# A change to a kernel

A Trainium2 kernel in raw Bass for eight cores. Each change is traced through the code before it is run; then its result is given, and at the end why.

## The inputs

From the reference program:

~~~python
kernel_name = 'mk_flamingo_gated_d1_seqx_r8_f29c62'
~~~

The reference program's inputs, by name, type and shape, before any split over the cores:

~~~text
x: float32 [16, 128, 128]
ctx_1024: float32 [16, 77, 128]
g_xattn: float32 [1]
g_ffn: float32 [1]
L0_xattn_Wq: float32 [128, 128]
L0_xattn_Wkv: float32 [128, 256]
L0_xattn_Wproj: float32 [128, 128]
L0_xattn_q_gamma: float32 [8]
L0_xattn_k_gamma: float32 [8]
L0_ffn_Wg: float32 [128, 8]
L0_ffn_bg: float32 [8]
L0_ffn_W1: float32 [8, 128, 512]
L0_ffn_b1: float32 [8, 512]
L0_ffn_W3: float32 [8, 128, 512]
L0_ffn_b3: float32 [8, 512]
L0_ffn_W2: float32 [8, 512, 128]
L0_ffn_b2: float32 [8, 128]
~~~

## The kernel

This version passes the check below. Parts that the changes do not touch are left out, as marked.

~~~python
import numpy as np
import concourse.bass as bass
from concourse import mybir
from concourse.alu_op_type import AluOpType as ALU
from contextlib import ExitStack
CORES = 8
BATCHES = 16
NB = BATCHES // CORES
P = 128
D = 128
T = NB * P
HEADS = 16
HD = D // HEADS
KEYS = 77
KP = KEYS + 1
FF = 512
EXPERTS = 8
FB = FF // P
UNITS = EXPERTS * FB
EW = 3 * FF
SLOT = 32
ROWG = P // SLOT
BLK = HEADS // ROWG
VPITCH = SLOT + HD
NK = NB * KEYS
LN_EPS, RMS_EPS, TOP_EPS = 1e-5, 1e-6, 1e-6
PAIRS = UNITS // 2
EP = FB // 2
LAG = 3
FFB = 4
NCH = 3
A_COLS = dict(wkv=2 * D, ctxT=NB * KP, wq=D, xT=T)
B_COLS = dict(gq=HD, gk=HD, bg=EXPERTS, iota=EXPERTS, wg=EXPERTS, b1=UNITS, b3=UNITS, b2=D,
              wp=D)
def places(cols):
    at, start = {}, 0
    for name, width in cols.items():
        at[name] = slice(start, start + width)
        start += width
    return at, start
A_AT, A_W = places(A_COLS)
B_AT, B_W = places(B_COLS)
XT_AT, WP_AT = A_AT["xT"].start, B_AT["wp"].start
SPLIT = EXPERTS - 2
POOL_FIRST = [(3, 0), (2, 2), (3, 1), (3, 2), (4, 0)]
POOL_LO = {2: [(4, 1), (4, 2)], 3: [(5, 0)], 4: [(5, 1)], 5: [(5, 2)], 6: [(6, 0)], 7: [(6, 1)], 8: [(6, 2)], 9: [(7, 0)],
           10: [(7, 1)], 11: [(7, 2)]}
HB, LEAD = 4, 2
WARM = dict(x2=2)
HOLD = dict(start=(2 * P,) * 3, norm=(4 * P, 4 * P, 2 * P))
FIRST_STEPS, STEPS = 6, 3
EARLY_CASTS = 2
LOADS = [(1, 0), (1, 1), (0, 0), (0, 1), (0, 2), (1, 2)] + [(e, k) for e in range(2, EXPERTS) for k in range(NCH)]
AHEAD = 3
ADDED = (6, 7, 9, 11, 13, 15)
def piece(k):
    return slice(k * FF, (k + 1) * FF)
def slot(e):
    return (e - 1) % SPLIT
def split_part(e, k):
    return slice(2 * FF, 2 * FF + 2 * P) if (e, k) == (EXPERTS - 1, 2) else piece(k)
def build(nc, in_a, in_b, in_g, in_w, c_rows, out):
    f32, f32r, u32 = mybir.dt.float32, mybir.dt.float32r, mybir.dt.uint32
    ACT, AX = mybir.ActivationFunctionType, mybir.AxisListType
    with ExitStack() as stack:
        def sb(name, shape, dt=f32):
            return stack.enter_context(nc.sbuf_tensor(name, shape, dt))
        def sem(name):
            return stack.enter_context(nc.semaphore(name))
        a_sb, b_sb = sb("a_sb", [P, A_W]), sb("b_sb", [P, WP_AT])
        xT, wq, wkv = (a_sb[:, A_AT[n]] for n in ("xT", "wq", "wkv"))
# ... lines 72 to 79 left out
        w_raw = sb("w_raw", [P, EXPERTS, EW])
        w_hi, w_lo = sb("w_hi", [P, SPLIT, EW], f32r), sb("w_lo", [P, SPLIT, EW], f32r)
        ident_sb = sb("ident_sb", [P, P])
        ident = ident_sb[:, :]
        mean_w, eps_w = sb("mean_w", [P, P]), sb("eps_w", [P, P])
        center, head_w = sb("center", [P, P]), sb("head_w", [P, P])
        filler = sb("filler", [P, 4 * P], f32r)
# ... lines 87 to 100 left out
        rden, oT = sb("rden", [P, NB, P]), sb("oT", [P, NB, P])
        wpg, wpc, wsum, wmean = sb("wpg", [P, D]), sb("wpc", [P, D]), sb("wsum", [P, 1]), sb("wmean", [P, 1])
# ... lines 103 to 105 left out
        x2 = sb("x2", [P, NB, P])
# ... lines 107 to 110 left out
        cw = sb("cw", [P, NB, EXPERTS])
        cT = sb("cT", [EXPERTS, T])
        cbc, hf = wide[:, 0:EXPERTS // 2, :].rearrange("p g (k t) -> p (g k) t", k=2), wide[:, EXPERTS // 2:EXPERTS // 2 + FFB, :]
        hh, hl = sb("hh", [P, HB, 2 * T], f32r), sb("hl", [P, HB, 2 * T], f32r)
        q_blk = sb("q_blk", [P, NB, BLK, P])
        yt, acc = early[:, 0:2, :, :].rearrange("p e b t -> p e (b t)"), early[:, 2, :, :].rearrange("p b t -> p (b t)")
        bank = [stack.enter_context(nc.psum_tensor(f"bank{i}", [P, 512], f32)) for i in range(8)]
        cm_ps, xc_ps, q_ps, k_ps = bank[0][:, 0:D], bank[7][:, 0:T], [bank[1][:, 0:P], bank[2][:, 0:P]], bank[3][:, 0:NK]
        msq_ps, msk_ps, v_ps = [bank[4][:, 0:P], bank[5][:, 0:P]], bank[6][:, 0:NK], bank[0][0:KEYS, 0:T]
        max_ps = [[bank[3], bank[6], bank[4], bank[7]], [bank[5], bank[3], bank[6], bank[2]]]
        mT_ps = [bank[2][:, 0:P], bank[0][:, 0:P]]
        score = [[bank[1], bank[0], bank[4], bank[7]], [bank[5], bank[3], bank[6], bank[2]]]
        o_ps = [bank[1][:, 0:P], bank[4][:, 0:P]]
        den_ps = [bank[1][:, P:2 * P], bank[5][:, 0:P]]
        c_eps, c_ps = [bank[7][:, 0:D + 1], bank[2][:, 0:D + 1]], [bank[7][:, 0:D], bank[2][:, 0:D]]
        x2T_ps = [bank[6][:, 0:P], bank[7][:, 0:P]]
        lg_ps = bank[2][:, 0:NB * EXPERTS]
        ex, cw1 = (bank[3][:, T + 16 * i:T + 16 * (i + 1)].rearrange("p (b e) -> p b e", b=NB) for i in range(2))
        topf, topv = (bank[3][:, T + 32 + 4 * i:T + 36 + 4 * i].rearrange("p (b k) -> p b k", b=NB) for i in range(2))
        rt = bank[3][:, T + 40:T + 40 + NB]
        cT_ps, acc_ps = bank[7][0:EXPERTS, T:2 * T], bank[3][:, 0:T]
        up = [(bank[0], bank[1])[(t - (t > 2)) % 2] for t in range(PAIRS)]
        gate = [(bank[4], bank[5], bank[2])[t % 3] for t in range(PAIRS)]
        up[2] = bank[7]
        y_ps = [bank[6 + e % 2][:, 0:T] for e in range(EXPERTS)]
        a_in, xT_in, b_in, wp_in, g_in, out_done = (
            sem(n) for n in ("a_in", "xT_in", "b_in", "wp_in", "g_in", "out_done"))
        w_in = [[sem(f"w_in{e}_{k}") for k in range(NCH)] for e in range(EXPERTS)]
# ... lines 139 to 157 left out
        score_full, probs_done = sem("score_full"), sem("probs_done")
        den_full, o_full, rden_done, oT_done = (sem(n) for n in ("den_full", "o_full", "rden_done", "oT_done"))
        wpg_done, wpc_done = sem("wpg_done"), sem("wpc_done")
        c_full, csum_done, rx_done, xn_done, x2T_full, x2_done = (
            sem(n) for n in ("c_full", "csum_done", "rx_done", "xn_done", "x2T_full", "x2_done"))
        x2h_done, x2l_done, lg_full, lg_done, ex_done, route_step = (
            sem(n) for n in ("x2h_done", "x2l_done", "lg_full", "lg_done", "ex_done", "route_step"))
        cT_full, cT_done, base_full = (sem(n) for n in ("cT_full", "cT_done", "base_full"))
        up_full, gate_full, silu_done, h_done, hh_done, hl_done, down_done = (
            sem(n) for n in ("up_full", "gate_full", "silu_done", "h_done", "hh_done", "hl_done", "down_done"))
        y_read, acc_done, out_ready = (sem(n) for n in ("y_read", "acc_done", "out_ready"))
        rows_out = sem("rows_out")
        c_in = [sem(f"c_in{e}") for e in range(EXPERTS)]
        ROUTED = 11
        block = stack.enter_context(nc.Block())
        def nth(b, j):
            return b * ROWG + j
        def rows(r):
            return slice(SLOT * r, SLOT * (r + 1))
        def half(h):
            return slice(2 * SLOT * h, 2 * SLOT * (h + 1))
        def cols(i):
            return slice(P * i, P * (i + 1))
        def on_vector(t):
            return EP <= t < PAIRS - 1 and (t % 2 == 1 or t == PAIRS - 2)
        def by_unit(t):
            return t < EP + LEAD
        def before(t):
            return t - 3 if t in (3, 4) else t - 2
        @block.sync
        def _(sp):
            sp.dma_start(a_sb[:, 0:XT_AT], in_a[:, 0:XT_AT]).then_inc(a_in, 16)
            sp.dma_start(a_sb[:, XT_AT:A_W], in_a[:, XT_AT:A_W]).then_inc(xT_in, 16)
            sp.dma_start(b_sb[:, :], in_b[:, 0:WP_AT]).then_inc(b_in, 16)
            for i in range(BLK):
                sp.dma_start(wp_sb[rows(i), :], in_b[:, WP_AT:B_W].rearrange("(r i d) c -> i r d c", r=ROWG, i=BLK)[i]
                             ).then_inc(wp_in, 16)
            for n, (e, k) in enumerate(LOADS):
                if n >= AHEAD:
                    ahead_e, ahead_k = LOADS[n - AHEAD]
                    sp.wait_ge(w_in[ahead_e][ahead_k], 16)
                sp.dma_start(w_raw[:, e, piece(k)], in_w[e, :, piece(k)]).then_inc(w_in[e][k], 16)
            sp.wait_ge(cT_done, 1)
            sp.dma_start(c_rows, cT[:, :]).then_inc(rows_out, 16)
            sp.wait_ge(rows_out, 16)
            for e in range(EXPERTS):
                if e >= 2:
                    sp.wait_ge(c_in[e - 2], 16)
                sp.dma_start(cbc[:, e, :], c_rows[e:e + 1, :].to_broadcast([P, T])).then_inc(c_in[e], 16)
            sp.wait_ge(out_ready, NB)
            sp.dma_start(out, acc[:, :]).then_inc(out_done, 16)
            sp.wait_ge(out_done, 16)
        @block.gpsimd
        def _(pool):
            def split_lo(e, k):
                if e == 1 and k > 0:
                    pool.wait_ge(hi1_done, k)
                else:
                    pool.wait_ge(hi_done[e], k + 1)
                s = split_part(e, k)
                nc.gpsimd.tensor_tensor(w_lo[:, slot(e), s], w_raw[:, e, s], w_hi[:, slot(e), s].bitcast(f32),
                                        ALU.subtract).then_inc(lo_done[e], 1)
            nc.gpsimd.memset(ident, 1.0).then_inc(one_done, 1)
            pool.wait_ge(one_done, 1)
            nc.gpsimd.affine_select(ident, ident, [[-1, P]], ALU.is_equal, 0.0, base=0, channel_multiplier=1).then_inc(id_done, 1)
            nc.gpsimd.memset(neg_half[:, :], -0.5).then_inc(half_done, 1)
            nc.gpsimd.memset(m_t[:, :, :], 0.0).then_inc(mt_init, 1)
            nc.gpsimd.memset(va[:, :, :, :], 0.0).then_inc(pool_init, 1)
            nc.gpsimd.memset(ones[:, :], 0.0).then_inc(pool_init, 1)
            pool.wait_ge(pool_init, 2)
            nc.gpsimd.memset(ones[:, :].rearrange("p (i s) -> p i s", i=BLK)[:, :, 0:HD], 1.0).then_inc(pool_init, 1)
            pool.wait_ge(ky_done, 1)
            nc.gpsimd.tensor_tensor(kt[:, :], ky[:, :], ky[:, :], ALU.mult).then_inc(kt_done, 1)
            for b in range(NB):
                pool.wait_ge(qy_done, b + 1)
                nc.gpsimd.tensor_tensor(qt[:, b, :], qy[:, b, :], qy[:, b, :], ALU.mult).then_inc(qt_done, 1)
            pool.wait_ge(kbd_done, 1)
            nc.gpsimd.tensor_tensor(kbd[:, 1, :, :], kn[:, KEYS:NK].unsqueeze(1).to_broadcast([P, BLK, KEYS]),
                                    of_row[:, :].unsqueeze(2).to_broadcast([P, BLK, KEYS]), ALU.mult).then_inc(kbd1_done, 1)
            for k in range(NCH):
                split_lo(1, k)
            pool.wait_ge(half_done, 1)
            for b in range(NB):
                pool.wait_ge(csum_done, b + 1)
                nc.gpsimd.tensor_tensor(rx[:, b:b + 1], csum[:, b:b + 1], neg_half[:, :], ALU.pow).then_inc(rx_done, 1)
            for k in range(2):
                split_lo(2, k)
            for e, k in POOL_FIRST:
                split_lo(e, k)
            for t in range(EP, PAIRS - 1):
                if not on_vector(t):
                    if t >= HB + EP:
                        pool.wait_ge(down_done, t - HB + 1)
                    units = 1 if by_unit(t) else 2
                    for k in range(0, 2, units):
                        pool.wait_ge(hh_done, 2 * (t - EP) + k + units)
                        s = slice(k * T, (k + units) * T)
                        nc.gpsimd.tensor_tensor(hl[:, t % HB, s], hf[:, t % FFB, s], hh[:, t % HB, s].bitcast(f32),
                                                ALU.subtract).then_inc(hl_done, units)
                for e, k in POOL_LO.get(t, []):
                    split_lo(e, k)
        @block.scalar
        def _(act):
# ... lines 261 to 265 left out
            def split_hi(e, k):
                act.wait_ge(w_in[e][k], 16)
                if e > SPLIT:
                    act.wait_ge(down_done, EP * (e - SPLIT + 1))
                s = split_part(e, k)
                nc.scalar.copy(w_hi[:, slot(e), s], w_raw[:, e, s]).then_inc(hi_done[e], 1)
            act.wait_ge(k_full, 1)
            nc.scalar.activation(ksq[:, :], k_ps, ACT.Square).then_inc(ksq_done, 1)
# ... lines 274 to 293 left out
            for b in range(NB):
                nc.scalar.copy(va[:, b, :, :].rearrange("p i (r s) -> p r i s", r=ROWG)[:, :, :, 0:HD],
                               v_ps[:, cols(b)].rearrange("p (r i d) -> p r i d", r=ROWG, i=BLK)).then_inc(v_done, 1)
            act.wait_ge(row_done, 1)
            def spread(b):
                act.wait_ge(qS_done, b + 1)
                for i in range(BLK):
                    nc.scalar.activation(q_blk[:, b, i, :], qS[:, b, :], ACT.Copy, scale=of_row[:, i:i + 1]).then_inc(qb_done[b], 1)
            def prob(b, r):
                act.wait_ge(score_full, nth(b, r) + 1)
                nc.scalar.activation(probs[:, b, r, :], score[b][r][0:KEYS, :], ACT.Exp).then_inc(probs_done, 1)
            def max_rows(h):
                act.wait_ge(mT_full, h + 1)
                nc.scalar.copy(mS[half(h), 0, :], mT_ps[0][half(h), :]).then_inc(mS_done, 1)
# ... lines 308 to 317 left out
            def square(b):
                act.wait_ge(c_full, b + 1)
                nc.scalar.activation(csq[:, b, :], c_eps[b], ACT.Square, accum_out=csum[:, b:b + 1]).then_inc(csum_done, 1)
            def x2_high(b):
                act.wait_ge(x2_done, b + 1)
                nc.scalar.copy(x2h[:, cols(b)], x2[:, b, :]).then_inc(x2h_done, 1)
            square(0)
            split_hi(2, 0)
# ... lines 326 to 335 left out
            def silu(t):
                act.wait_ge(up_full, t + 1)
                if FFB <= t < FFB + EP:
                    act.wait_ge(down_done, t - FFB + 1)
                elif t >= FFB:
                    if on_vector(t - FFB):
                        act.wait_ge(h_done, 2 * (t - FFB) + 2)
                    else:
                        act.wait_ge(hl_done, t - FFB - EP + 2)
                for k in range(2):
                    nc.scalar.activation(hf[:, t % FFB, k * T:(k + 1) * T], up[t][:, k * T:(k + 1) * T], ACT.Silu,
                                         bias=b1[:, 2 * t + k:2 * t + k + 1]).then_inc(silu_done, 1)
            def high(t):
                if t >= HB + EP:
                    act.wait_ge(down_done, t - HB + 1)
                units = 1 if by_unit(t) and not on_vector(t) else 2
                for k in range(0, 2, units):
                    act.wait_ge(h_done, 2 * t + k + units)
                    s = slice(k * T, (k + units) * T)
                    nc.scalar.copy(hh[:, t % HB, s], gate[t][:, s] if on_vector(t) else hf[:, t % FFB, s]
                                   ).then_inc(hh_done, units)
            late = [(e, k) for e in range(3, EXPERTS) for k in range(NCH)][1:]
            for t in range(PAIRS):
# ... lines 359 to 366 left out
                if t == 2:
                    act.wait_ge(cT_full, 1)
                    nc.scalar.copy(cT[:, :], cT_ps).then_inc(cT_done, 1)
        @block.vector
        def _(dve):
            ve = nc.vector
            steps = [0]
            def link(ins):
                steps[0] += 1
                ins.then_inc(dve_step, 1)
                dve.wait_ge(dve_step, steps[0])
            def hold():
                return ve.memset(pad[:, :], 0.0)
            ve.memset(filler[:, :].bitcast(f32), 1.0).then_inc(init, 1)
            ve.memset(mean_w[:, :], 1.0 / D).then_inc(init, 1)
            ve.memset(eps_w[:, :], RMS_EPS / D)
# ... lines 383 to 386 left out
            link(ve.tensor_reduce(of_head[:, :], ident.rearrange("p (h d) -> p h d", d=HD), AX.X, ALU.add))
            ve.tensor_scalar(center[:, :], ident, 1.0 / D, None, ALU.subtract).then_inc(center_done, 1)
            ve.tensor_scalar(head_w[:, :].rearrange("p (h d) -> p h d", d=HD),
                             of_head[:, :].unsqueeze(2).to_broadcast([P, HEADS, HD]), 1.0 / HD, None,
                             ALU.mult).then_inc(head_done, 1)
            ve.tensor_reduce(of_row[:, :], of_head[:, :].rearrange("p (r i) -> p i r", i=BLK), AX.X,
                             ALU.add).then_inc(row_done, 1)
            ve.tensor_reduce(pick[:, :], ident.rearrange("p (r s) -> p s r", r=ROWG)[:, 0:BLK, :], AX.X,
                             ALU.max).then_inc(pick_done, 1)
# ... lines 396 to 405 left out
            dve.wait_ge(wp_in, 16 * BLK)
            ve.tensor_scalar(wpg[:, :], wp, gates[:, 0:1], None, ALU.mult).then_inc(wpg_done, 1)
            dve.wait_ge(wpg_done, 1)
            link(ve.tensor_reduce(wsum[:, :], wpg[:, :], AX.X, ALU.add))
            link(ve.tensor_scalar(wmean[:, :], wsum[:, :], 1.0 / D, None, ALU.mult))
            ve.tensor_scalar(wpc[:, :], wpg[:, :], wmean[:, 0:1], None, ALU.subtract).then_inc(wpc_done, 1)
            def scale_q(b):
                dve.wait_ge(qy_done, b + 1)
                ve.scalar_tensor_tensor(out=qg[:, b, :], in0=q_ps[b], scalar=-0.5, in1=qy[:, b, :],
                                        op0=ALU.mult, op1=ALU.mult).then_inc(qg_done, 1)
            def refine_q(b):
                dve.wait_ge(qt_done, b + 1)
                ve.scalar_tensor_tensor(out=msq_ps[b], in0=msq_ps[b], scalar=RMS_EPS * LN_EPS, in1=qt[:, b, :],
                                        op0=ALU.add, op1=ALU.mult).then_inc(qu_done, 1)
            def finish_q(b):
                dve.wait_ge(qg_done, b + 1)
                dve.wait_ge(qu_done, b + 1)
                ve.scalar_tensor_tensor(out=qS[:, b, :], in0=msq_ps[b], scalar=-3.0, in1=qg[:, b, :],
                                        op0=ALU.add, op1=ALU.mult).then_inc(qS_done, 1)
            dve.wait_ge(ky_done, 1)
            ve.scalar_tensor_tensor(out=kg[:, :], in0=k_ps, scalar=gcol[:, 0:1], in1=ky[:, :],
# ... lines 427 to 429 left out
            ve.scalar_tensor_tensor(out=msk_ps, in0=msk_ps, scalar=RMS_EPS, in1=kt[:, :],
                                    op0=ALU.add, op1=ALU.mult).then_inc(ku_done, 1)
            refine_q(0)
            dve.wait_ge(kg_done, 1)
            dve.wait_ge(ku_done, 1)
            ve.scalar_tensor_tensor(out=kn[:, :], in0=msk_ps, scalar=-3.0, in1=kg[:, :],
                                    op0=ALU.add, op1=ALU.mult).then_inc(kn_done, 1)
            finish_q(0)
            dve.wait_ge(kn_done, 1)
# ... lines 439 to 444 left out
            def largest(b, r):
                dve.wait_ge(max_full[b], r + 1)
                ve.tensor_reduce(m_t[:, b, SLOT * r:SLOT * r + BLK],
                                 max_ps[b][r][:, 0:BLK * KEYS].rearrange("p (i t) -> p i t", i=BLK),
                                 AX.X, ALU.max, negate=True).then_inc(max_done[b], 1)
            for b in range(NB):
                for r in range(ROWG):
                    largest(b, r)
            dve.wait_ge(mT_full, 3)
            ve.tensor_copy(mS[:, 1, :], mT_ps[1]).then_inc(mS1_done, 1)
            def divide(b):
                dve.wait_ge(den_full, b + 1)
                if b == 0:
                    dve.wait_ge(o_full, 1)
                ve.reciprocal(rden[:, b, :], den_ps[b]).then_inc(rden_done, 1)
                dve.wait_ge(rden_done, b + 1)
                dve.wait_ge(o_full, b + 1)
                ve.tensor_tensor(oT[:, b, :], o_ps[b], rden[:, b, :], ALU.mult).then_inc(oT_done, 1)
            for k in range(1, NCH):
                dve.wait_ge(w_in[1][k], 16)
                ve.tensor_copy(w_hi[:, 0, piece(k)], w_raw[:, 1, piece(k)]).then_inc(hi1_done, 1)
            divide(0)
            divide(1)
            def normed(b):
                dve.wait_ge(rx_done, b + 1)
                ve.tensor_scalar(xn[:, b, :], c_ps[b], rx[:, b:b + 1], float(D) ** 0.5, ALU.mult, ALU.mult).then_inc(xn_done, 1)
            def x2_copy(b):
                dve.wait_ge(x2T_full, b + 1)
                ve.tensor_copy(x2[:, b, :], x2T_ps[b]).then_inc(x2_done, 1)
            def x2_low(b):
                dve.wait_ge(x2h_done, b + 1)
                ve.tensor_tensor(x2l[:, cols(b)], x2T_ps[b], x2h[:, cols(b)].bitcast(f32),
                                 ALU.subtract).then_inc(x2l_done, 1)
            normed(0)
            x2_copy(0)
            normed(1)
            x2_copy(1)
            dve.wait_ge(lg_full, NB)
            in_bank = lg_ps.rearrange("p (b e) -> p b e", b=NB)
            link(ve.tensor_tensor(in_bank, in_bank, bg.unsqueeze(1).to_broadcast([P, NB, EXPERTS]), ALU.add))
            link(ve.tensor_reduce(r4[:, :], in_bank, AX.X, ALU.max))
            ve.tensor_tensor(lg[:, :, :], in_bank, r4[:, :].unsqueeze(2).to_broadcast([P, NB, EXPERTS]),
# ... lines 487 to 489 left out
            routed = [0]
            def route(ins):
                routed[0] += 1
                ins.then_inc(route_step, 1)
            def wide(ap, n):
                return ap.unsqueeze(2).to_broadcast([P, NB, n])
            def each_batch(op):
                hold()
                for b in range(NB):
                    ins = op(b)
                return ins
            def each_pick(op):
                hold()
                for b in range(NB):
                    for k in range(2):
                        ins = op(b, k)
                return ins
            def after_exp():
                dve.wait_ge(ex_done, 1)
                return ve.tensor_reduce(s4[:, :], ex, AX.X, ALU.add)
# ... lines 510 to 527 left out
            def router_steps(n):
                for _ in range(min(n, len(router))):
                    if routed[0]:
                        dve.wait_ge(route_step, routed[0])
                    route(router.pop(0)())
            def hidden(t):
                dve.wait_ge(gate_full, t + 1)
                for k in range(2):
                    dve.wait_ge(silu_done, 2 * t + k + 1)
                    s = slice(k * T, (k + 1) * T)
                    ve.scalar_tensor_tensor(out=gate[t][:, s] if on_vector(t) else hf[:, t % FFB, s], in0=gate[t][:, s],
                                            scalar=b3[:, 2 * t + k:2 * t + k + 1], in1=hf[:, t % FFB, s],
                                            op0=ALU.add, op1=ALU.mult).then_inc(h_done, 1)
                router_steps(STEPS)
            def low(t):
                dve.wait_ge(hh_done, 2 * (t - EP) + 2)
                if t >= HB + EP:
                    dve.wait_ge(down_done, t - HB + 1)
                ve.tensor_tensor(hl[:, t % HB, :], gate[t][:, :], hh[:, t % HB, :].bitcast(f32),
                                 ALU.subtract).then_inc(low_done, 1)
            def weigh_last():
                dve.wait_ge(down_done, PAIRS)
                dve.wait_ge(acc_done, EXPERTS - 2)
                dve.wait_ge(c_in[EXPERTS - 1], 16)
                last, halves = (EXPERTS - 1) % 2, [cols(b) for b in range(NB)]
                for s in halves:
                    ve.tensor_tensor(yt[:, last, s], y_ps[-1][:, s], cbc[:, EXPERTS - 1, s],
                                     ALU.mult).then_inc(y_read, 1)
                dve.wait_ge(acc_done, EXPERTS - 1)
                for b, s in enumerate(halves):
                    dve.wait_ge(y_read, EXPERTS + b)
                    ve.tensor_tensor(acc[:, s], acc[:, s], yt[:, last, s], ALU.add).then_inc(out_ready, 1)
            def weigh(e):
                dve.wait_ge(down_done, EP * (e + 1))
                dve.wait_ge(c_in[e], 16)
                if e >= 2:
                    dve.wait_ge(acc_done, e - 1)
                ve.tensor_tensor(yt[:, e % 2, :], y_ps[e], cbc[:, e, :],
                                 ALU.mult).then_inc(y_read, 1)
            def add(e):
                dve.wait_ge(y_read, e + 1)
                if e == 0:
                    dve.wait_ge(base_full, 1)
                else:
                    dve.wait_ge(acc_done, e)
                ve.tensor_tensor(acc_ps if e < EXPERTS - 2 else acc[:, :], acc_ps, yt[:, e % 2, :],
                                 ALU.add).then_inc(acc_done, 1)
            router_steps(FIRST_STEPS)
            for t in range(PAIRS):
                if t == PAIRS - 1:
                    low(t - 1)
                hidden(t)
                if on_vector(t - 1) and t < PAIRS - 1:
                    low(t - 1)
                if t in ADDED:
                    weigh(ADDED.index(t))
                    add(ADDED.index(t))
            weigh(EXPERTS - 2)
            add(EXPERTS - 2)
            weigh_last()
        @block.tensor
        def _(pe):
            def three(dst, a_hi, a_lo, b_hi, b_lo, start=True, stop=True):
                nc.tensor.matmul(dst, a_hi, b_hi, start=start, stop=False)
                nc.tensor.matmul(dst, a_lo, b_hi, start=False, stop=False)
                return nc.tensor.matmul(dst, a_hi, b_lo, start=False, stop=stop)
            def mm(dst, a, b, start=True, stop=True, **more):
                return nc.tensor.matmul(dst, a, b, start=start, stop=stop, **more)
            SPARE = bank[0]
            def warm(n, into):
                for _ in range(n):
                    nc.tensor.matmul(into[:, 0:2 * P], filler[:, 0:P], filler[:, 0:2 * P], start=True, stop=True)
            def hold(widths, into):
                for w in widths:
                    mm(into[:, 0:w], filler[:, 0:P].bitcast(f32), filler[:, 0:w].bitcast(f32))
            pe.wait_ge(init, 3)
            hold(HOLD["start"], bank[6])
            pe.wait_ge(a_in, 16)
            mm(cm_ps, mean_w[:, :], wq).then_inc(cm_full, 1)
            mm(k_ps, wkv[:, 0:D], ctxT).then_inc(k_full, 1)
            pe.wait_ge(xT_in, 16)
            pe.wait_ge(center_done, 1)
            mm(xc_ps, center[:, :], xT).then_inc(xc_full, 1)
            pe.wait_ge(wc_done, 1)
            for b in range(NB):
                mm(q_ps[b], wc[:, :], xT[:, cols(b)]).then_inc(q_full, 1)
            pe.wait_ge(head_done, 1)
            pe.wait_ge(ksq_done, 1)
            mm(msk_ps, head_w[:, :], ksq[:, :]).then_inc(msk_full, 1)
            pe.wait_ge(xsq_done, 1)
            for b in range(NB):
                mm(msq_ps[b], eps_w[:, :], xsq[:, b, :], stop=False)
                pe.wait_ge(qsq_done, b + 1)
                mm(msq_ps[b], head_w[:, :], qsq[:, b, :], start=False).then_inc(msq_full, 1)
            for b in range(NB):
                ins = mm(v_ps[:, cols(b)], ctxT[:, b, :], wkv[:, D:2 * D])
            ins.then_inc(v_full, 1)
            hold(HOLD["norm"], bank[7])
            def largest(b, r):
                mm(max_ps[b][r][:, 0:BLK * KEYS], qS[rows(r), b, :],
                   kbd[rows(r), b, :, :].rearrange("p i t -> p (i t)")).then_inc(max_full[b], 1)
            def turn_half(h):
                seen = slice(0, 2 * SLOT * (h + 1))
                nc.tensor.transpose(mT_ps[0][seen, :], m_t[:, 0, seen], ident).then_inc(mT_full, 1)
            def scores(b, groups):
                pe.wait_ge(qb_done[b], BLK)
                for r in groups:
                    mm(score[b][r][0:KEYS, :], kn[rows(r), b * KEYS:(b + 1) * KEYS],
                       q_blk[rows(r), b, :, :].rearrange("p i t -> p (i t)"),
                       stop=False, skip_group_check=True)
            def less_max(b, groups):
                for i in range(BLK):
                    for r in groups:
                        ins = mm(score[b][r][0:KEYS, cols(i)],
                                 pick[rows(r), i:i + 1].to_broadcast([SLOT, KEYS]), mS[rows(r), b, :],
                                 start=False, stop=True, skip_group_check=True)
                        if i == BLK - 1:
                            ins.then_inc(score_full, 1)
            def weighted(b, r):
                for i in range(BLK):
                    ins = mm(o_ps[b][rows(i), :], va[:, b, i, rows(r)], probs[:, b, r, cols(i)],
                             start=(r == 0), stop=(r == ROWG - 1), skip_group_check=True)
                if r == ROWG - 1:
                    ins.then_inc(o_full, 1)
            def summed(b, r):
                for i in range(BLK):
                    ins = mm(den_ps[b][rows(i), :], ones[:, rows(r)], probs[:, b, r, cols(i)],
                             start=(r == 0 and b == 1), stop=(r == ROWG - 1), skip_group_check=True)
                if r == ROWG - 1:
                    ins.then_inc(den_full, 1)
            def centered(b):
                mm(c_ps[b], xT[:, cols(b)], center[:, :], stop=False, skip_group_check=True)
                mm(c_eps[b][:, D:D + 1], mean_w[:, :], eps_root[:, :], start=False, skip_group_check=True)
            def attended(b):
                pe.wait_ge(oT_done, b + 1)
                pe.wait_ge(wpc_done, 1)
                mm(c_ps[b], oT[:, b, :], wpc[:, :], start=False, skip_group_check=True).then_inc(c_full, 1)
            def turn_x2(b):
                pe.wait_ge(xn_done, b + 1)
                nc.tensor.transpose(x2T_ps[b], xn[:, b, :], ident).then_inc(x2T_full, 1)
            def logits(b):
                pe.wait_ge(x2_done, b + 1)
                mm(lg_ps[:, b * EXPERTS:(b + 1) * EXPERTS], x2[:, b, :], wg).then_inc(lg_full, 1)
            pe.wait_ge(kbd_done, 1)
            pe.wait_ge(qS_done, 1)
# ... lines 673 to 684 left out
            less_max(0, (0, 1))
            pe.wait_ge(max_done[0], ROWG)
            turn_half(1)
            scores(0, (2, 3))
            pe.wait_ge(mS_done, 2)
            largest(1, ROWG - 1)
            less_max(0, (2, 3))
            pe.wait_ge(pool_init, 3)
            pe.wait_ge(probs_done, 1)
            weighted(0, 0)
            summed(0, 0)
            pe.wait_ge(probs_done, 2)
            pe.wait_ge(max_done[1], ROWG)
            nc.tensor.transpose(mT_ps[1], m_t[:, 1, :], ident).then_inc(mT_full, 1)
            scores(1, range(ROWG))
            pe.wait_ge(mS1_done, 1)
            less_max(1, range(ROWG))
            for r in range(1, ROWG):
                pe.wait_ge(probs_done, r + 1)
                weighted(0, r)
                summed(0, r)
            for r in range(ROWG):
                pe.wait_ge(probs_done, nth(1, r) + 1)
                if r == ROWG - 1:
                    centered(0)
                summed(1, r)
                weighted(1, r)
            attended(0)
            centered(1)
            mm(acc_ps, ident, xT, stop=False, skip_group_check=True)
            attended(1)
            pe.wait_ge(wpg_done, 1)
            for b in range(NB):
                mm(acc_ps[:, cols(b)], wpg[:, :], oT[:, b, :], start=False, stop=False, skip_group_check=True)
            turn_x2(0)
            warm(WARM["x2"], SPARE)
            def first(t, m, b):
                for k in range(2):
                    pe.wait_ge(w_in[0][k], 16)
                pe.wait_ge(x2_done, b + 1)
                dst, full = ((up[t], up_full), (gate[t], gate_full))[m]
                for k in range(2):
                    c = m * FF + (2 * t + k) * P
                    ins = mm(dst[:, k * T + b * P:k * T + (b + 1) * P], w_raw[:, 0, c:c + P], x2[:, b, :])
                if b == NB - 1:
                    ins.then_inc(full, 1)
            first(0, 0, 0)
            turn_x2(1)
# ... lines 733 to 735 left out
            first(1, 0, 0)
            first(0, 0, 1)
            first(0, 1, 1)
            first(1, 1, 0)
            first(1, 0, 1)
            first(1, 1, 1)
            def up_gate(t):
                e = t // EP
                if t == EP:
                    pe.wait_ge(x2h_done, NB)
                    pe.wait_ge(x2l_done, NB)
                    pe.wait_ge(lg_done, 1)
                if t % EP == 0 and e > 0:
                    pe.wait_ge(hi_done[e], 1 if e == 1 else 2)
                    if e == 1:
                        pe.wait_ge(hi1_done, 1)
                    pe.wait_ge(lo_done[e], 2)
                for m, (dst, full) in enumerate(((up[t], up_full), (gate[t], gate_full))):
                    if m == 0 and t > 2:
                        pe.wait_ge(silu_done, 2 * before(t) + 2)
                    elif m == 1 and on_vector(t - 3):
                        pe.wait_ge(low_done, (t - 3 - EP) // 2 + 1)
                    elif m == 1 and t > 2:
                        pe.wait_ge(h_done, 2 * (t - 3) + 2)
                    for k in range(2):
                        c = m * FF + (2 * (t % EP) + k) * P
                        ins = three(dst[:, k * T:(k + 1) * T], w_hi[:, slot(e), c:c + P], w_lo[:, slot(e), c:c + P],
                                    x2h[:, :], x2l[:, :])
                    ins.then_inc(full, 1)
            def down(t):
                e = t // EP
                if t == 0:
                    pe.wait_ge(w_in[e][2], 16)
                elif t % EP == 0:
                    if e == 1:
                        pe.wait_ge(hi1_done, NCH - 1)
                    else:
                        pe.wait_ge(hi_done[e], NCH)
                    pe.wait_ge(lo_done[e], NCH)
                if t % EP == 0 and e >= 2:
                    pe.wait_ge(y_read, e - 1)
                for k in range(2):
                    f = 2 * (t % EP) + k
                    c, s = 2 * FF + f * P, slice(k * T, (k + 1) * T)
                    if e == 0 or t == PAIRS - 1:
                        pe.wait_ge(h_done, 2 * t + k + 1)
                        ins = mm(y_ps[e], w_raw[:, e, c:c + P], hf[:, t % FFB, s], start=(f == 0), stop=(f == FB - 1))
                        continue
                    if on_vector(t):
                        pe.wait_ge(low_done, (t - EP) // 2 + 1)
                    else:
                        pe.wait_ge(hl_done, t - EP + (k + 1 if by_unit(t) else 2))
                    ins = three(y_ps[e], w_hi[:, slot(e), c:c + P], w_lo[:, slot(e), c:c + P],
                                hh[:, t % HB, s], hl[:, t % HB, s], start=(f == 0), stop=(f == FB - 1))
                ins.then_inc(down_done, 1)
            up_gate(EP)
            for t in range(PAIRS):
                if t + LAG < PAIRS:
                    up_gate(t + LAG)
                if t == 1:
                    pe.wait_ge(route_step, ROUTED)
                    pe.wait_ge(silu_done, 6)
                    for b in range(NB):
                        ins = nc.tensor.transpose(cT_ps[:, cols(b)], cw[:, b, :], ident)
                    ins.then_inc(cT_full, 1)
                if t == 2:
                    pe.wait_ge(cT_done, 1)
                down(t)
                if t == 2:
                    mm(acc_ps, b2, cT[:, :], start=False, skip_group_check=True).then_inc(base_full, 1)
_PROGRAM = {}
def program():
    if "nc" not in _PROGRAM:
        nc = bass.Bass("TRN2", target_bir_lowering=False)
        f32 = mybir.dt.float32
        shapes = {"in_a": (P, A_W), "in_b": (P, B_W), "in_g": (P, 2), "in_w": (EXPERTS, P, EW)}
        args = [nc.dram_tensor(n, s, f32, kind="ExternalInput").ap() for n, s in shapes.items()]
        c_rows = nc.dram_tensor("c_rows", (EXPERTS, T), f32, kind="Internal").ap()
        out = nc.dram_tensor("out_T", (D, T), f32, kind="ExternalOutput").ap()
        build(nc, *args, c_rows, out)
        _PROGRAM["nc"] = nc
    return _PROGRAM["nc"]
# ... lines 818 to 821 left out
    def rows(a, n=P):
        return np.repeat(np.asarray(a).reshape(1, -1), n, axis=0)
    def tall(a):
        a = np.asarray(a)
        return np.concatenate([a, np.zeros((P - a.shape[0], a.shape[1]), np.float32)], axis=0)
    def blocks(a):
        return np.asarray(a).reshape(UNITS, P).T
    def turned(a):
        return a.transpose(2, 0, 1).reshape(D, -1)
# ... lines 831 to 852 left out
~~~

## The check

Each version is built for the chip and then run in the instruction-level simulator with its race detector on. The run must end, and the outputs must be finite and agree with the reference within bounds. A version can fail by a data race, a semaphore race, a deadlock, NaN or inf, wrong values, a read of memory that it has not written, or a refusal by the build. The simulator fills memory that was never written with NaN and refuses most reads of bytes that still belong to an earlier tile.

## Change 1, to the kernel above

~~~diff
--- before.py
+++ after.py
@@ -46,13 +46,13 @@
 POOL_LO = {2: [(4, 1), (4, 2)], 3: [(5, 0)], 4: [(5, 1)], 5: [(5, 2)], 6: [(6, 0)], 7: [(6, 1)], 8: [(6, 2)], 9: [(7, 0)],
            10: [(7, 1)], 11: [(7, 2)]}
 HB, LEAD = 4, 2
-WARM = dict(x2=2)
 HOLD = dict(start=(2 * P,) * 3, norm=(4 * P, 4 * P, 2 * P))
 FIRST_STEPS, STEPS = 6, 3
 EARLY_CASTS = 2
-LOADS = [(1, 0), (1, 1), (0, 0), (0, 1), (0, 2), (1, 2)] + [(e, k) for e in range(2, EXPERTS) for k in range(NCH)]
+LOADS = [(1, 0), (1, 1), (0, 0), (0, 1), (0, 2), (1, 2)] + [(e, k) for e in range(2, EXPERTS - 1) for k in range(NCH)]
 AHEAD = 3
-ADDED = (6, 7, 9, 11, 13, 15)
+LAST_LOADS = (1, 2, 3)
+ADDED = (6, 7, 9, 11, 13, 14)
 def piece(k):
     return slice(k * FF, (k + 1) * FF)
 def slot(e):
@@ -121,7 +121,7 @@
         mT_ps = [bank[2][:, 0:P], bank[0][:, 0:P]]
         score = [[bank[1], bank[0], bank[4], bank[7]], [bank[5], bank[3], bank[6], bank[2]]]
         o_ps = [bank[1][:, 0:P], bank[4][:, 0:P]]
-        den_ps = [bank[1][:, P:2 * P], bank[5][:, 0:P]]
+        den_ps = [bank[0][:, P:2 * P], bank[5][:, 0:P]]
         c_eps, c_ps = [bank[7][:, 0:D + 1], bank[2][:, 0:D + 1]], [bank[7][:, 0:D], bank[2][:, 0:D]]
         x2T_ps = [bank[6][:, 0:P], bank[7][:, 0:P]]
         lg_ps = bank[2][:, 0:NB * EXPERTS]
@@ -166,7 +166,7 @@
         up_full, gate_full, silu_done, h_done, hh_done, hl_done, down_done = (
             sem(n) for n in ("up_full", "gate_full", "silu_done", "h_done", "hh_done", "hl_done", "down_done"))
         y_read, acc_done, out_ready = (sem(n) for n in ("y_read", "acc_done", "out_ready"))
-        rows_out = sem("rows_out")
+        rows_out, x_added = sem("rows_out"), sem("x_added")
         c_in = [sem(f"c_in{e}") for e in range(EXPERTS)]
         ROUTED = 11
         block = stack.enter_context(nc.Block())
@@ -192,11 +192,13 @@
             for i in range(BLK):
                 sp.dma_start(wp_sb[rows(i), :], in_b[:, WP_AT:B_W].rearrange("(r i d) c -> i r d c", r=ROWG, i=BLK)[i]
                              ).then_inc(wp_in, 16)
+            def load(e, k):
+                sp.dma_start(w_raw[:, e, piece(k)], in_w[e, :, piece(k)]).then_inc(w_in[e][k], 16)
             for n, (e, k) in enumerate(LOADS):
                 if n >= AHEAD:
                     ahead_e, ahead_k = LOADS[n - AHEAD]
                     sp.wait_ge(w_in[ahead_e][ahead_k], 16)
-                sp.dma_start(w_raw[:, e, piece(k)], in_w[e, :, piece(k)]).then_inc(w_in[e][k], 16)
+                load(e, k)
             sp.wait_ge(cT_done, 1)
             sp.dma_start(c_rows, cT[:, :]).then_inc(rows_out, 16)
             sp.wait_ge(rows_out, 16)
@@ -204,6 +206,8 @@
                 if e >= 2:
                     sp.wait_ge(c_in[e - 2], 16)
                 sp.dma_start(cbc[:, e, :], c_rows[e:e + 1, :].to_broadcast([P, T])).then_inc(c_in[e], 16)
+                if e in LAST_LOADS:
+                    load(EXPERTS - 1, LAST_LOADS.index(e))
             sp.wait_ge(out_ready, NB)
             sp.dma_start(out, acc[:, :]).then_inc(out_done, 16)
             sp.wait_ge(out_done, 16)
@@ -240,8 +244,7 @@
             for b in range(NB):
                 pool.wait_ge(csum_done, b + 1)
                 nc.gpsimd.tensor_tensor(rx[:, b:b + 1], csum[:, b:b + 1], neg_half[:, :], ALU.pow).then_inc(rx_done, 1)
-            for k in range(2):
-                split_lo(2, k)
+                split_lo(2, b)
             for e, k in POOL_FIRST:
                 split_lo(e, k)
             for t in range(EP, PAIRS - 1):
@@ -452,19 +455,16 @@
                     largest(b, r)
             dve.wait_ge(mT_full, 3)
             ve.tensor_copy(mS[:, 1, :], mT_ps[1]).then_inc(mS1_done, 1)
+            def invert(b):
+                dve.wait_ge(den_full, b + 1)
+                ve.reciprocal(rden[:, b, :], den_ps[b]).then_inc(rden_done, 1)
             def divide(b):
-                dve.wait_ge(den_full, b + 1)
-                if b == 0:
-                    dve.wait_ge(o_full, 1)
-                ve.reciprocal(rden[:, b, :], den_ps[b]).then_inc(rden_done, 1)
                 dve.wait_ge(rden_done, b + 1)
                 dve.wait_ge(o_full, b + 1)
                 ve.tensor_tensor(oT[:, b, :], o_ps[b], rden[:, b, :], ALU.mult).then_inc(oT_done, 1)
             for k in range(1, NCH):
                 dve.wait_ge(w_in[1][k], 16)
                 ve.tensor_copy(w_hi[:, 0, piece(k)], w_raw[:, 1, piece(k)]).then_inc(hi1_done, 1)
-            divide(0)
-            divide(1)
             def normed(b):
                 dve.wait_ge(rx_done, b + 1)
                 ve.tensor_scalar(xn[:, b, :], c_ps[b], rx[:, b:b + 1], float(D) ** 0.5, ALU.mult, ALU.mult).then_inc(xn_done, 1)
@@ -475,7 +475,11 @@
                 dve.wait_ge(x2h_done, b + 1)
                 ve.tensor_tensor(x2l[:, cols(b)], x2T_ps[b], x2h[:, cols(b)].bitcast(f32),
                                  ALU.subtract).then_inc(x2l_done, 1)
+            invert(0)
+            divide(0)
+            invert(1)
             normed(0)
+            divide(1)
             x2_copy(0)
             normed(1)
             x2_copy(1)
@@ -567,11 +571,14 @@
             def add(e):
                 dve.wait_ge(y_read, e + 1)
                 if e == 0:
-                    dve.wait_ge(base_full, 1)
+                    dve.wait_ge(x_added, 1)
                 else:
                     dve.wait_ge(acc_done, e)
                 ve.tensor_tensor(acc_ps if e < EXPERTS - 2 else acc[:, :], acc_ps, yt[:, e % 2, :],
                                  ALU.add).then_inc(acc_done, 1)
+            def add_x():
+                dve.wait_ge(base_full, 1)
+                ve.tensor_tensor(acc_ps, acc_ps, xT, ALU.add).then_inc(x_added, 1)
             router_steps(FIRST_STEPS)
             for t in range(PAIRS):
                 if t == PAIRS - 1:
@@ -579,6 +586,8 @@
                 hidden(t)
                 if on_vector(t - 1) and t < PAIRS - 1:
                     low(t - 1)
+                if t == ADDED[0] - 1:
+                    add_x()
                 if t in ADDED:
                     weigh(ADDED.index(t))
                     add(ADDED.index(t))
@@ -593,10 +602,6 @@
                 return nc.tensor.matmul(dst, a_hi, b_lo, start=False, stop=stop)
             def mm(dst, a, b, start=True, stop=True, **more):
                 return nc.tensor.matmul(dst, a, b, start=start, stop=stop, **more)
-            SPARE = bank[0]
-            def warm(n, into):
-                for _ in range(n):
-                    nc.tensor.matmul(into[:, 0:2 * P], filler[:, 0:P], filler[:, 0:2 * P], start=True, stop=True)
             def hold(widths, into):
                 for w in widths:
                     mm(into[:, 0:w], filler[:, 0:P].bitcast(f32), filler[:, 0:w].bitcast(f32))
@@ -652,7 +657,7 @@
             def summed(b, r):
                 for i in range(BLK):
                     ins = mm(den_ps[b][rows(i), :], ones[:, rows(r)], probs[:, b, r, cols(i)],
-                             start=(r == 0 and b == 1), stop=(r == ROWG - 1), skip_group_check=True)
+                             start=(r == 0), stop=(r == ROWG - 1), skip_group_check=True)
                 if r == ROWG - 1:
                     ins.then_inc(den_full, 1)
             def centered(b):
@@ -662,6 +667,8 @@
                 pe.wait_ge(oT_done, b + 1)
                 pe.wait_ge(wpc_done, 1)
                 mm(c_ps[b], oT[:, b, :], wpc[:, :], start=False, skip_group_check=True).then_inc(c_full, 1)
+            def moved(b):
+                mm(acc_ps[:, cols(b)], wpg[:, :], oT[:, b, :], start=(b == 0), stop=False, skip_group_check=True)
             def turn_x2(b):
                 pe.wait_ge(xn_done, b + 1)
                 nc.tensor.transpose(x2T_ps[b], xn[:, b, :], ident).then_inc(x2T_full, 1)
@@ -692,32 +699,36 @@
             pe.wait_ge(pool_init, 3)
             pe.wait_ge(probs_done, 1)
             weighted(0, 0)
-            summed(0, 0)
             pe.wait_ge(probs_done, 2)
             pe.wait_ge(max_done[1], ROWG)
             nc.tensor.transpose(mT_ps[1], m_t[:, 1, :], ident).then_inc(mT_full, 1)
             scores(1, range(ROWG))
             pe.wait_ge(mS1_done, 1)
             less_max(1, range(ROWG))
+            for r in range(ROWG):
+                pe.wait_ge(probs_done, r + 1)
+                summed(0, r)
             for r in range(1, ROWG):
-                pe.wait_ge(probs_done, r + 1)
                 weighted(0, r)
-                summed(0, r)
-            for r in range(ROWG):
-                pe.wait_ge(probs_done, nth(1, r) + 1)
-                if r == ROWG - 1:
-                    centered(0)
-                summed(1, r)
+            pe.wait_ge(probs_done, nth(1, 0) + 1)
+            summed(1, 0)
+            weighted(1, 0)
+            pe.wait_ge(probs_done, nth(1, 1) + 1)
+            summed(1, 1)
+            centered(0)
+            attended(0)
+            pe.wait_ge(probs_done, nth(1, 2) + 1)
+            summed(1, 2)
+            pe.wait_ge(probs_done, nth(1, 3) + 1)
+            summed(1, 3)
+            for r in range(1, ROWG):
                 weighted(1, r)
-            attended(0)
             centered(1)
-            mm(acc_ps, ident, xT, stop=False, skip_group_check=True)
+            pe.wait_ge(wpg_done, 1)
+            moved(0)
+            turn_x2(0)
             attended(1)
-            pe.wait_ge(wpg_done, 1)
-            for b in range(NB):
-                mm(acc_ps[:, cols(b)], wpg[:, :], oT[:, b, :], start=False, stop=False, skip_group_check=True)
-            turn_x2(0)
-            warm(WARM["x2"], SPARE)
+            moved(1)
             def first(t, m, b):
                 for k in range(2):
                     pe.wait_ge(w_in[0][k], 16)
@@ -739,6 +750,12 @@
             first(1, 1, 0)
             first(1, 0, 1)
             first(1, 1, 1)
+            def turn_weights():
+                pe.wait_ge(route_step, ROUTED)
+                pe.wait_ge(silu_done, 6)
+                for b in range(NB):
+                    ins = nc.tensor.transpose(cT_ps[:, cols(b)], cw[:, b, :], ident)
+                ins.then_inc(cT_full, 1)
             def up_gate(t):
                 e = t // EP
                 if t == EP:
@@ -751,6 +768,8 @@
                         pe.wait_ge(hi1_done, 1)
                     pe.wait_ge(lo_done[e], 2)
                 for m, (dst, full) in enumerate(((up[t], up_full), (gate[t], gate_full))):
+                    if m == 1 and t == EP + 2:
+                        turn_weights()
                     if m == 0 and t > 2:
                         pe.wait_ge(silu_done, 2 * before(t) + 2)
                     elif m == 1 and on_vector(t - 3):
@@ -792,12 +811,6 @@
             for t in range(PAIRS):
                 if t + LAG < PAIRS:
                     up_gate(t + LAG)
-                if t == 1:
-                    pe.wait_ge(route_step, ROUTED)
-                    pe.wait_ge(silu_done, 6)
-                    for b in range(NB):
-                        ins = nc.tensor.transpose(cT_ps[:, cols(b)], cw[:, b, :], ident)
-                    ins.then_inc(cT_full, 1)
                 if t == 2:
                     pe.wait_ge(cT_done, 1)
                 down(t)
~~~

### Trace

1. Hunks in order.
- `WARM` goes; `LOADS` stops at expert 6; `LAST_LOADS = (1, 2, 3)`; `ADDED` ends in 14 instead of 15.
- `den_ps[0]` moves from bank 1 to bank 0, columns 128–255.
- New semaphore `x_added`.
- Sync: `load(e, k)`; expert 7's three pieces are issued inside the `cbc` loop.
- Pool: `split_lo(2, b)` interleaves with the `rx` instructions.
- Vector: `divide` splits into `invert` and `divide`, after the definitions; order invert 0, divide 0, invert 1, normed 0, divide 1.
- Vector: `add(0)` waits on `x_added`; `add_x()` runs at t = 5.
- Tensor: `warm` and `SPARE` go; `summed` starts at r = 0 for both batches; `moved(b)` is new.
- Tensor: attention tail reordered; `centered(0)` and `attended(0)` come earlier; the xT identity matmul goes.
- Tensor: `turn_weights` moves from t = 1 of the main loop into `up_gate(EP + 2)`, before its gate half.

2. Loads. EP = 2, and expert 7 was in `LOADS` before. Now its pieces go out after `cT_done`, after the `cbc` DMAs of e = 1, 2, 3. `LAST_LOADS.index(e)` gives k = 0, 1, 2, so all three pieces get `w_in[7][k]`. `c_rows` and `cbc` keep their waits. Could this cycle? `cT_done` needs the scalar copy at t = 2, which needs `cT_full`. The first consumer of `w_in[7]` is `split_hi(7, k)`, which also waits `down_done >= 4`. Its place in the scalar loop is omitted (lines 359 to 366); since down(3) must precede it and down(2) is behind `cT_done`, it cannot legitimately stand before the t = 2 copy. No cycle follows from the load order.

3. `den_ps[0]` in bank 0. Users of bank 0: `cm_ps`, `v_ps`, `mT_ps[0]`, `score[0][1]`, later `up[0]`. `summed(0, 0)` has start=True into bank 0 columns 128–255, in quadrants i = 0..3. `score[0][1]` is bank 0 over 77 rows and 512 columns; its reader is `prob(0, 1)`, the second Exp. `summed(0, 0)` now comes after `pe.wait_ge(probs_done, 2)` and then again `probs_done >= 1`. The second Exp counts nth(0,1)+1 = 2 if the scalar order is r = 0, 1 first; `probs_done` waits use that order. So score bank 0 has been read. `mT_ps[0]` in bank 0 columns 0–127 is read by `max_rows(0/1)`; `mS_done >= 2` precedes. Closed by those two waits.

4. has_written in bank 0: `start` for i = 0..3 each addresses one quadrant (`rows(i)`), so each clears only its own. Later r = 1..3 accumulate. Nothing else writes bank 0 with start until `first(0, 0, 0)`. The former b = 0 version had no start because `o_ps[0]` shares bank 1 with it; `weighted(0, 0)` with start in bank 1 is now alone. `summed(1, 0)` starts in bank 5, before `weighted(1, 0)`, which starts in bank 4. Separate banks, as before.

5. Bank 5 and bank 4 versus scores of batch 1: `score[1]` is banks 5, 3, 6, 2. `den_ps[1]` in bank 5 requires Exp (1,0) done: `probs_done >= nth(1, 0) + 1 = 5`. `o_ps[1]` in bank 4 requires score[0][2] read: Exp 3, which is below 5. `c_ps[0]` in bank 7: score[0][3], Exp 4, done by count 5. `centered(0)` now stands after count 6; fine. `centered(1)` writes bank 2: score[1][3] needs Exp 8; it stands after `nth(1, 3) + 1 = 8`. Closed.

6. Does `weighted(0, r)` for r = 1..3 still have its waits? The `summed` loop just before waits up to `probs_done >= 4`, so yes. `weighted(1, r)` for r = 1..3 follows count 8.

7. Cycle question: `attended(0)` waits `oT_done >= 1` before `summed(1, 2)`. `divide(0)` needs `rden_done >= 1` and `o_full >= 1`. `o_full` comes from `weighted(0, 3)`, earlier on the tensor queue; `den_full >= 1` likewise. Before them the vector queue holds `hi1` copies waiting on `w_in[1][k]`, with loads that wait only on loads; (1,2) is sixth. Vector's `mT_full >= 3` comes from earlier tensor code. No cycle.

8. Vector continues: `invert(1)` needs `den_full` 2, from `summed(1, 3)`, after `attended(0)`; satisfiable. `normed(0)` needs `rx_done >= 1`, from Pool, from `csum_done`, from `square(0)` on `c_full >= 1`; `attended(0)` issues that. Then `divide(1)` gives `oT_done` 2. Tensor meanwhile: `moved(0)` and `turn_x2(0)` wait on `xn_done >= 1`, which precedes `divide(1)` on vector. `attended(1)` waits `oT_done >= 2`. All progress. The scalar side: `square(0)` then `split_hi(2, 0)`, then omitted lines. Where the Exps sit relative to `square(0)` is omitted (308–317); `square(0)` follows `square`'s definition, after the probs presumably. `summed(1, 2)` waits on Exps that do not depend on `square`, so either place lets them run.

9. Pool: at b = 0, `rx` then `split_lo(2, 0)`, which waits `hi_done[2] >= 1`; scalar issues `split_hi(2, 0)` right after `square(0)`. At b = 1, `csum_done >= 2`, then `split_lo(2, 1)`. `square(1)` needs `c_full` 2, hence `attended(1)`, hence `divide(1)`, hence `normed(0)`, hence rx 0: already issued. Scalar's next omitted lines may place `split_hi(2, 1)` before or after `square(1)`; Pool needs it only after the second `rx`. No cycle.

10. PSUM collisions: `invert(0)` reads bank 0 on vector. Which tensor writes into bank 0 come next? `first(0, 0, 0)` into `up[0]`, which is after `attended(1)`, after `oT_done >= 2`, after `rden_done`. `invert(0)` waits `den_full >= 1`, the last bank 0 write. `divide(0)` reads bank 1 (`o_ps[0]`); next bank 1 writer is `first(1, ...)`, later still. Before, both lay in bank 1 and the reciprocal also waited for `o_full`; the dropped wait goes with the bank change. `invert(1)` reads bank 5 after `den_full >= 2`, while tensor writes bank 4 with `weighted(1, r)`: another bank. `divide(1)` waits `o_full >= 2`. `normed(0)` and `square(0)` both read bank 7 on two engines, but `normed(0)` follows `rx_done`, after `csum_done`. Ordered.

11. `centered(1)` writes bank 2 `c_eps[1]`, and the `D:D+1` column; `mT_ps[0]` is bank 0, and the bank 2 `mT_ps` entry is `mT_ps[0]`. Correction: the list reads `mT_ps = [bank[2], bank[0]]`, so `mT_ps[0]` is bank 2 and `mT_ps[1]` is bank 0. Then step 3 needs redoing: the batch 1 transpose writes bank 0 columns 0–127, after `probs_done >= 2`, and `ve.tensor_copy(mS[:, 1, :], mT_ps[1])` reads it on vector. `summed(0, 0)` into bank 0 comes after `pe.wait_ge(mS1_done, 1)`. So the read is complete, and the transpose's own data is no longer wanted when the start clears bits. The bank change is the reason for moving `summed(0, 0)`; that wait closes it.

12. `acc_ps`, bank 3 columns 0–255. `moved(0)` start=True clears all of bank 3's bits on four quadrants; then columns 128–255 by `moved(1)` with start=False find clear bits and overwrite. In the Trainium skill's PSUM page, that is the allowed idiom with disjoint columns. Bank 3's earlier use: `score[1][1]` read by Exp 6, done. Does anything between set columns 128–255 of bank 3? Router scratch `ex`, `cw1` begins at column T = 256 and is vector/scalar written, which leaves the bits alone. Good.

13. Collision on bank 3: `moved(1)` on the tensor engine against vector/scalar. Scalar's and vector's bank 3 writes (`ex` etc.) need `lg_full`, from logits after `x2_done`, on the tensor queue after `moved(1)`; matmuls complete in order, so `lg_full` implies `moved(1)` done. `base_full` matmul at t = 2 writes bank 3 after `cT_done`, which follows `route_step >= ROUTED`, so the router is finished with bank 3. Closed.

14. `moved` operands: `wpg` with `wpg_done >= 1` before; `oT[:, 0]` after `attended(0)`'s wait; `oT[:, 1]` after `attended(1)`'s. Legal.

15. xT term. `add_x` reads `acc_ps` (PSUM) and `xT` (SBUF), one PSUM input, writes PSUM fp32: legal. `xT` is [P, T] and acc_ps [P, 256]: the same shape, though `a_sb`'s slice could be three-dimensional by an omitted line; the matmul `xT[:, cols(b)]` shows 2-D. xT's load: vector never plainly waits `xT_in`, but `base_full` is from a tensor instruction after `pe.wait_ge(xT_in, 16)`; transitive. `add(0)` waits `x_added`, then `add_x` result is visible. `add_x` at t = 5, ADDED[0] = 6. `base_full` from t = 2 of the main loop on tensor; vector at t = 5 has done hidden(5), needing gate_full 6, from up_gate(5), issued at loop t = 2 before down(2) and base. So no cycle: base needs `cT_done` only, and tensor's next waits on vector are h_done for t ≤ 5.

16. `turn_weights`, inside up_gate(4), at m = 1. up_gate(4) runs in loop t = 1, since LAG = 3; previously the transpose followed it. So now it comes between up[4] and gate[4]. It waits `route_step >= 11` and `silu_done >= 6`. Vector: `FIRST_STEPS` 6, then 3 per hidden: after hidden(0) 9, hidden(1) 11 (12 capped). hidden(1) needs gate_full 2, from `first(1,1,1)`. Fine. silu_done 6 is silu(2), needing up_full 3 from up_gate(2). Does hf for silu(2) need anything? FFB = 4, t = 2: no. Scalar before silu(2) may hold splits with only load waits; loads (e ≤ 6) are free. `cT_ps` is bank 7 columns 256–511, rows 0–7; `up[2]` is bank 7, read by silu(2): closed by `silu_done >= 6`. The transpose clears bank 7's bits; y_ps[1] later starts anew at down(2).

17. Scalar's cT copy at t = 2 and vector after: gate[4] = gate bank 5 (4 % 3 = 1) waits `h_done >= 2*(1)+2 = 4`. down(0), down(1) still follow. Tensor writing bank 7 at down(2) is behind `cT_done`. First scalar wait `cT_full` at t = 2 cannot block what turn_weights needs unless omitted lines 359–366 put silu(2) later. Before, the copy at t = 2 blocked gate[4] not at all; of the silus, silu(0..2) must precede turn_weights in the scalar order, same as before. Fine.

18. ADDED 14: weigh(5), add(5) at t = 14 instead of 15. weigh(5) waits `down_done >= 12`, i.e. down(11). Tensor reaches down(11) after up_gate(14), which needs gate of 11 read: low(11) or h_done. Vector at t = 14 runs hidden(14) first: gate_full 15, from up_gate(14), issued in loop t = 11 before down(11). down(11) needs low_done for t = 11: on_vector(11) true; low(11) runs at t = 12. `on_vector(t - 1)` at t = 14 gives low(13) before weigh, needing hh_done from scalar's high(13); scalar's high(13) may depend on down_done ≥ 10. OK. Then up_gate(15) at loop t = 12 waits `low_done` or `h_done` for 12 and silu(13); issued before. down(12) onward needs y_read ≥ 5 (e = 6: `y_read, e - 1`), satisfied by weigh(4) at t = 13. No cycle.

19. low(14) is at t = 15, and down(14) needs it; vector after weigh(5) proceeds to it. weigh(5) waits `acc_done >= 4` and `c_in[5]`. `c_in[5]` DMA follows loads of expert 7, which add no wait of their own. Good. The collision of vector on bank 7 (y_ps[5]) against tensor: down(14), e = 7, writes bank 7 after `y_read >= 6`; weigh(5) makes it 6. add on bank 3: tensor has no bank 3 writes after base. Closed.

20. Race on `yt`: weigh(5) writes yt[1] after `acc_done >= 4`, by when add(3) is done. `yt` aliases `early`, whose other users are partly left out, but the first weigh stays at t = 6. The removed SPARE warm wrote bank 0 only; no wait went with it, and `filler` is still used by `hold`.

21. Removed mm(acc_ps, ident, xT): on completion no increment, so no semaphore count changes with it. `rden_done`: `divide(0)` waits 1 after `invert(0)`, `divide(1)` waits 2: each value met by one engine's in-order increments. `hi_done[2]` counts on Pool unchanged.

22. Weighing. Riskiest new access is `summed(0, 0)` into bank 0, closed by `probs_done >= 2` together with `mS1_done >= 1`; next, the split accumulation in bank 3, closed by the start on `moved(0)` only. The remaining doubt is in left-out scalar lines, especially the order of expert 7's casts against its delayed loads. No fault stands, so a pass is forecast.

Verdict before the run: it passes the check (chance of passing: 84 in 100).

### Result

The version passed the check. It also gave the right result on a Trainium2 chip.

## Why change 1 passed

A near version failed with a data race:

~~~text
PsumBankConflict: PSUM bank conflict (core 0): DVE READ(bank1) and the earlier PE WRITE(bank1) both use PSUM bank 1, partitions 0-31, and nothing orders them: the earlier instruction is PE instruction #98 and engine DVE is only synchronized with PE instructions through #89.
Prior Instruction I-845 :  PE Matmult out=[dt.float32@bank1_set:[[512, 32], [1, 128]]] in=[dt.float32@wide_set+1536:[[4096, 77], [1, 128]], dt.float32@va_set+96:[[1280, 77], [1, 32]]] start_tensor_calc=False stop_tensor_calc=True tile_size=(128, 32) tile_position=(0, 0) 
[cut]
~~~

From that version to this one (the hunks that bear on the fault; 6 others are left out):

~~~diff
--- before.py
+++ after.py
@@ -122,5 +122,5 @@
         score = [[bank[1], bank[0], bank[4], bank[7]], [bank[5], bank[3], bank[6], bank[2]]]
         o_ps = [bank[1][:, 0:P], bank[4][:, 0:P]]
-        den_ps = [bank[1][:, P:2 * P], bank[5][:, 0:P]]
+        den_ps = [bank[0][:, P:2 * P], bank[5][:, 0:P]]
         c_eps, c_ps = [bank[7][:, 0:D + 1], bank[2][:, 0:D + 1]], [bank[7][:, 0:D], bank[2][:, 0:D]]
         x2T_ps = [bank[6][:, 0:P], bank[7][:, 0:P]]
@@ -658,5 +658,5 @@
                 for i in range(BLK):
                     ins = mm(den_ps[b][rows(i), :], ones[:, rows(r)], probs[:, b, r, cols(i)],
-                             start=(r == 0 and b == 1), stop=(r == ROWG - 1), skip_group_check=True)
+                             start=(r == 0), stop=(r == ROWG - 1), skip_group_check=True)
                 if r == ROWG - 1:
                     ins.then_inc(den_full, 1)
@@ -700,5 +700,4 @@
             pe.wait_ge(probs_done, 1)
             weighted(0, 0)
-            summed(0, 0)
             pe.wait_ge(probs_done, 2)
             pe.wait_ge(max_done[1], ROWG)
@@ -707,5 +706,5 @@
             pe.wait_ge(mS1_done, 1)
             less_max(1, range(ROWG))
-            for r in range(1, ROWG):
+            for r in range(ROWG):
                 pe.wait_ge(probs_done, r + 1)
                 summed(0, r)
~~~

The place most easily broken is bank 1. `weighted(0, r)` for r = 1 to 3 now follows the loop of `summed(0, r)`, so `den_full` rises while tensor writes to `o_ps[0]` in bank 1 are still to come. `invert(0)` waits only for `den_full`; the kernel before had `if b == 0: dve.wait_ge(o_full, 1)`. What holds is `den_ps = [bank[0][:, P:2 * P], bank[5][:, 0:P]]`, so the reciprocal reads bank 0. `divide(0)` reads bank 1 only after `o_full`.

The near version kept `bank[1][:, P:2 * P]`. The message names a PE write with `va_set+96` at tile position (0, 0): `weighted(0, 3)`, i = 0, since 96 = 32 × 3. The vector read is likely the reciprocal of `invert(0)`. If the PE ids count these matmuls, #89 is the last `summed(0, 3)`, and #98 is nine later, after four each of r = 1 and r = 2.

The rule is on the Trainium skill's PSUM page and in the message: two engines on one bank and quadrant need ordering, even on other columns. Bank 0 also holds `mT_ps[1]`, so `summed(0, 0)` moved behind `pe.wait_ge(mS1_done, 1)`. The start of `weighted(0, 0)` clears bits in bank 1 only, so `summed(0, 0)` takes its own `start=(r == 0)`.

The trace in hindsight. The forecast was right. Step 10 decided it: it tied the dropped `o_full` wait to the bank move, with step 11 ordering bank 0's reuse. False: step 3, "`mT_ps[0]` in bank 0"; the list gives bank 2, and `mT_ps[1]` is in bank 0, as step 11 corrects. Step 15, "base needs `cT_done` only": the base matmul follows `down(2)` on the tensor queue, which also waits for `hi1_done` 2, `lo_done[1]` 3 and `hl_done`. Its "next waits on vector are `h_done`" is false too: `up_gate(6)` and `down(3)` wait for `low_done` 1, which `low(3)` gives at vector t = 4, before `add_x()`. Step 17, "`down(0)`, `down(1)` still follow": `down(0)` runs in loop t = 0, before `up_gate(4)`; only `down(1)` follows. Step 8 has `moved(0)` wait on `xn_done`; only `turn_x2(0)` does. Its "either place lets them run" holds only for the seventh and eighth Exp: `attended(0)` stands behind `probs_done` 6, so the first six must precede `square(0)`. Steps 2, 8, 9, 13, 16 and 17 rested partly on left-out scalar, logits or router lines; the result settles their doubts for this version's simulator run, and the chip gave the right result.

To carry over. When a change splits a PSUM read from a wait or moves accumulations past the increment it waits for, list every later matmul into the same bank and quadrants, other columns included. If the bank is moved instead, check the new bank's earlier readers.
